# A change to a kernel

A Trainium2 kernel in raw Bass. Each change is traced through the code before it is run; then its result is given, and at the end why.

## The inputs

From the reference program:

~~~python
kernel_name = 'mk_vit_tower_d1_tok_img768_r4_f00210'
~~~

The reference program's inputs, by name, type and shape:

~~~text
x: float32 [16, 3, 64, 64]
L0_tok_W0: float32 [64, 48]
L0_tok_b0: float32 [64]
L0_tok_W1: float32 [64, 192]
L0_tok_b1: float32 [64]
L0_tok_W2: float32 [64, 768]
L0_tok_b2: float32 [64]
L0_tok_Wf: float32 [192, 192]
L0_tok_bf: float32 [192]
L0_tok_idx0: int32 [4096]
L0_tok_idx1: int32 [1024]
L0_tok_idx2: int32 [256]
L0_attn_W_attn: float32 [192, 576]
L0_attn_b_attn: float32 [576]
L0_attn_W_proj: float32 [192, 192]
L0_attn_b_proj: float32 [192]
L0_ffn_weights_in: float32 [21, 192]
L0_ffn_weights_out: float32 [21, 192]
~~~

## The kernel

This version passes the check below. Parts that the changes do not touch are left out, as marked.

~~~python
import concourse.bass as bass
from concourse import mybir
from contextlib import ExitStack
B, CH, IMG = 16, 3, 64
GP, EMB = 16, 64
D = 3 * EMB
S = IMG * IMG // GP
P = 128
TT = S // P
NT = B * TT
H, HS = 12, 16
HALF = D // 2
# ... lines 13 to 19 stand in the diff
KM = KQ + 2
G = 3
HG = H // G
SU = 9
SCALE = 0.25
class Image:
    def __init__(self, pair, off):
        self.pair, self.off = pair, off
        number = off if isinstance(pair, int) else None
        self.first, self.second, self.late, self.last = number == 0, number == 1, number == B - 2, number == B - 1
    def __add__(self, n):
        return Image(self.pair, self.off + n)
    def __sub__(self, n):
        return Image(self.pair, self.off - n)
# ... lines 34 to 40 stand in the diff
    ACT = mybir.ActivationFunctionType
    AX = mybir.AxisListType
    ctx = ExitStack()
    with ctx:
        def sb(name, shape, dt=fp32):
            return ctx.enter_context(nc.sbuf_tensor(name, shape, dt))
        def sem(name):
            return ctx.enter_context(nc.semaphore(name))
        ID = sb("ID", [P, P])
        CARRY = sb("CARRY", [1, 2])
        IDB = sb("IDB", [P, P], bf16)
        MASKQ = sb("MASKQ", [P, 4, P], bf16)
        W0S = sb("W0S", [EMB, GP * F0])
        W1S = sb("W1S", [HALF, 2, EMB])
        W2S = sb("W2S", [F2, GP, EMB])
# ... lines 56 to 63 stand in the diff
        BV = sb("BV", [P, D])
        BP = sb("BP", [P, D])
        I0 = sb("I0", [P, TT * GP], i32)
        I1 = sb("I1", [P, GP // 2], i32)
# ... lines 68 to 70 left out
        HT = sb("HT", [P, NT, D])
        ST = sb("ST", [P, NT, 6])
        MV = sb("MV", [P, NT, 2])
        VE = sb("VE", [P, NT])
        SD = sb("SD", [P, NT])
        RSTD = sb("RSTD", [P, NT])
        NMR = sb("NMR", [P, NT])
        XN = sb("XN", [P, TT, D])
        XNT = sb("XNT", [HALF, 2, S])
        PART = [sb(f"PART{i}", [HALF, 4, S], bf16) for i in range(PARTS)]
        RES = sb("RES", [HALF, 4, S])
# ... lines 82 to 85 left out
        MP = sb("MP", [P, G, TT, 2, HG], bf16)
        MT = sb("MT", [2 * HG, G, S], bf16)
        OT = sb("OT", [P, 3, S])
        RC = sb("RC", [P, TT, H])
        ON = sb("ON", [P, TT, D])
        ONT = sb("ONT", [HALF, 2, S])
# ... lines 92 to 98 stand in the diff
            G1 = tok("G1", [P, GP // 2, B * F1])
            G2 = tok("G2", [P, 2, B * F2])
            G0R = tok("G0R", [P, TT, B, GP * F0])
            G1R = tok("G1R", [P, B, HALF])
            G1T = tok("G1T", [HALF, 2, B, T1])
            G2T = tok("G2T", [F2, GP, B, T2])
            E1 = tok("E1", [EMB, B * T1])
            E2 = tok("E2", [EMB, B * T2])
# ... lines 107 to 122 stand in the diff
        g2_in, g1_in = sem("g2_in"), sem("g1_in")
        g1r_ok, g0r_ok = sem("g1r_ok"), sem("g0r_ok")
        g0_in = [sem(f"g0_in{t}") for t in range(TT)]
        pe_a, pe_d = sem("pe_a"), sem("pe_d")
        act_a, dve_d = sem("act_a"), sem("dve_d")
        va_init = sem("va_init")
        stat, var_ok, sd_ok, rstd_ok, nmr_ok = sem("stat"), sem("var_ok"), sem("sd_ok"), sem("rstd_ok"), sem("nmr_ok")
        xn_ok, xt_ps, xnt_ok, qk_ps, p0_ok, r_ok, p1_ok, p2_ok = [
            sem(n) for n in ("xn_ok", "xt_ps", "xnt_ok", "qk_ps", "p0_ok", "r_ok", "p1_ok", "p2_ok")]
        stored, stacked = [sem(f"stored_{w}") for w in "qk"], sem("stacked")
        v_ps, v_ok = sem("v_ps"), sem("v_ok")
        s_ps, max_ok, mh_ok, mp_ok, mt_ps, mt_ok = [
            sem(n) for n in ("s_ps", "max_ok", "mh_ok", "mp_ok", "mt_ps", "mt_ok")]
# ... lines 136 to 152 stand in the diff
        def _(sp):
            for t, src in ((I2, ix2), (I1, ix1), (I0, ix0)):
                sp.dma_start(t[:, :], src).then_inc(ld_idx, 16)
            sp.dma_start(ID[:, :], identf).then_inc(ld_const, 16)
            sp.dma_start(W2S[:, :, :], w2t.rearrange("(g f) e -> f g e", g=GP)).then_inc(ld_const, 16)
            sp.dma_start(W1S[:, :, :], w1t.rearrange("(g f) e -> f g e", g=2)).then_inc(ld_const, 16)
            sp.dma_start(WFS[:, :, :], wft.rearrange("(l e) o -> e l o", l=3)).then_inc(ld_const, 16)
            sp.dma_start(W0S[:, :], w0).then_inc(ld_const, 16)
            sp.dma_start(BC[:, :], bcol).then_inc(ld_const, 16)
            for t, src in ((BFB, bf), (BV, bv), (BP, bp)):
                sp.dma_start(t[:, :], src.rearrange("(a n) -> a n", a=1).broadcast_to([P, D])).then_inc(ld_const, 16)
            sp.dma_start(LH[GP * F0:P, :, :].rearrange("k (b t) n -> k b (t n)", b=B),
                         interp.rearrange("k (a n) -> k a n", a=1).broadcast_to([T2 + T1, B, S])).then_inc(ld_interp, 16)
            sp.dma_start(BQK[:, :], bqk).then_inc(ld_const, 16)
            sp.dma_start(WA[:, :, :], wa.rearrange("(k p) n -> p k n", k=2)).then_inc(ld_const, 16)
# ... lines 168 to 173 stand in the diff
            for b in range(B):
                r = (b % 8) * T2
                sp.dma_start(RH[GP * F0:GP * F0 + T2, b, :], Z2[r:r + T2, b // 8, :]).then_inc(ld_z2, 16)
            def step(b, par, has_front, has_own=True):
                def fixed(value):
                    return value if isinstance(value, int) else sp.snap(value)
                f = b + 1
                image, half, whole = fixed(f.count(1)), fixed(f.count(2, 1)), fixed(f.count(2, 2))
                in_dram = fixed(f.count(16 * PARTS, 16 * PARTS))
                in_rows = [fixed(b.count(G, g + 1)) for g in range(G)] if has_own else None
                view = parts[bass.ds(image, 1), :, :, :, :].rearrange("a n (w m) p s -> (a n) w (m p s)", w=2) if has_front else None
                def store(w, n):
                    if has_front:
                        sp.wait_ge((p0_ok, p1_ok, p2_ok)[n], half if w == 0 else whole)
                        sp.dma_start(parts[bass.ds(image, 1), n, 2 * w:2 * w + 2, :, :].rearrange("a m p s -> p (a m) s"),
                                     PART[n][:, 2 * w:2 * w + 2, :]).then_inc(stored[w], 16)
                def load(w, dst):
                    if has_front:
                        sp.wait_ge(stored[w], in_dram)
# ... lines 193 to 198 left out
                def maxima(g):
                    if has_own:
                        sp.wait_ge(mt_ok, in_rows[g])
# ... lines 202 to 222 left out
            for k in range(NT // 4):
                sp.wait_ge(o_ok, 2 * k + 2)
                sp.dma_start(out[4 * k * P:(4 * k + 4) * P, :].rearrange("(t p) d -> p t d", p=P),
                             OUTS[:, 2 * (k % 2):2 * (k % 2) + 2, :].rearrange("p a (t d) -> p (a t) d", d=D)).then_inc(out_ok[k % 2], 16)
            for n in range(2):
                sp.wait_ge(out_ok[n], 16 * (NT // 8))
        @block.gpsimd
        def _(pool):
# ... lines 231 to 239 left out
            for i in range(2):
                pool.memset(VA[i][:, :, :, HS:32], 0.0).then_inc(va_init, 1)
            pool.wait_ge(va_init, 2)
            for i in range(2):
                pool.memset(VA[i][:, :, :, HS:HS + 1], 1.0).then_inc(va_init, 1)
                pool.wait_ge(va_init, 3 + 2 * i)
# ... lines 246 to 253 stand in the diff
                                   ALU.subtract).then_inc(p2_ok, 1)
            def causal(b, g, own):
                n = 2 * g + own
                if not (b.first and n == 0):
                    pool.wait_ge(carried, b.count(6, n))
                pool.wait_ge(exp_ok, b.count(SU, 3 * g + 2 + own))
                pool.tensor_tensor(CARRY[:, 1:2], CARRY[:, 0:1], CARRY[:, 0:1], ALU.add).then_inc(carried, 1)
# ... lines 261 to 282 left out
                step(Image(i, 0), True, True)
                step(Image(i, 1), True, True)
            step(Image(0, B - 2), True, True)
# ... lines 286 to 291 stand in the diff
            job = 0
            def a_bank():
                return BANK[job % 4]
            for b in range(B):
                act.wait_ge(pe_a, job + 1)
                nc.scalar.copy(G2T[:, :, b, :], a_bank()[0:F2, 0:2 * P].rearrange("f (g t) -> f g t", t=T2)).then_inc(act_a, 1)
# ... lines 298 to 302 left out
            nc.scalar.copy(Z2[:, :, :], a_bank()[:, 0:2 * D].rearrange("p (a d) -> p a d", a=2)).then_inc(act_a, 1)
# ... lines 304 to 309 left out
            nc.scalar.copy(RH[0:GP * F0, :, :], C0[:, :].rearrange("p (a d) -> p a d", a=1).broadcast_to([GP * F0, B, D])).then_inc(act_a, 1)
# ... lines 311 to 317 left out
            act.wait_ge(var_ok, 1)
            nc.scalar.activation(SD[:, :], VE[:, :], ACT.Sqrt).then_inc(sd_ok, 1)
            def front(b):
                act.wait_ge(xt_ps, b.count(1, 1))
                nc.scalar.copy(XNT[:, :, :], BANK[MB][0:HALF, :].rearrange("p (k s) -> p k s", k=2)).then_inc(xnt_ok, 1)
            def first_part(b, w):
                act.wait_ge(qk_ps, b.count(2, w + 1))
                if not b.first:
                    act.wait_ge(stored[w], b.count(16 * PARTS))
# ... lines 327 to 330 left out
            def middle(b, w):
                act.wait_ge(r_ok, b.count(2, w + 1))
                nc.scalar.copy(PART[1][:, 2 * w:2 * w + 2, :], RES[:, 2 * w:2 * w + 2, :]).then_inc(p1_ok, 1)
            def outputs_t(b):
                act.wait_ge(t2_ps, b.count(1, 1))
                nc.scalar.copy(ONT[:, :, :], BANK[MA][0:HALF, :].rearrange("p (k s) -> p k s", k=2)).then_inc(ont_ok, 1)
            def out_group(b, late):
                if not b.first and not late:
                    act.wait_ge(t1_ps, b.count(2))
                if late:
                    act.wait_ge(av_ps, b.count(3, 3))
                    nc.scalar.copy(OT[:, 2, :], BANK[O_BANK[1]][:, 0:S]).then_inc(ot_ok, 1)
                else:
                    act.wait_ge(av_ps, b.count(3, 2))
                    nc.scalar.copy(OT[:, 0:2, :], BANK[O_BANK[0]][:, :].rearrange("p (g s) -> p g s", g=2)).then_inc(ot_ok, 1)
            def exp(b, par, v):
                act.wait_ge(st_ps, b.count(SU, v + 1))
                if not b.first and v % 3 == 0:
                    act.wait_ge(av_ps, (b - 1).count(3, v // 3 + 1))
                nc.scalar.activation(PT[:, v, :], BANK[T_BANK[(SU * par + v) % 2]][:, :], ACT.Exp, scale=SCALE).then_inc(exp_ok, 1)
            def maxima(b, g):
                act.wait_ge(mt_ps, b.count(G, g + 1))
                bank = MA if g == 0 else MB
                nc.scalar.copy(MT[:, g, :], BANK[bank][0:2 * HG, 0:S // 2].bitcast(bf16)).then_inc(mt_ok, 1)
            def step(b, par, has_ahead, has_front, has_back, has_old):
# ... lines 356 to 382 left out
                exp(b, par, 5)
# ... lines 384 to 391 left out
            with act.Fori(1, B // 2 - 1) as i:
                step(Image(i, 0), 0, True, True, True, True)
                step(Image(i, 1), 1, True, True, True, True)
# ... lines 395 to 419 stand in the diff
            job = 0
            def d_bank():
                return BANK[4 + job % 4]
            dve.wait_ge(g1_in, 16 * (GP // 2))
            nc.vector.tensor_copy(G1R[:, :, :].rearrange("p b (g f) -> p g b f", f=F1), G1[:, :, :].rearrange("p g (b f) -> p g b f", f=F1)).then_inc(g1r_ok, 1)
            for q in range(4):
                dve.wait_ge(pe_d, job + 1)
                nc.vector.tensor_copy(G1T[:, :, 4 * q:4 * q + 4, :],
                                      d_bank()[0:HALF, :].rearrange("p (b g t) -> p g b t", b=4, g=2)).then_inc(dve_d, 1)
                job += 1
            dve.wait_ge(pe_d, job + 1)
            nc.vector.tensor_tensor(CB[:, :], d_bank()[:, 0:D], BFB[:, :], ALU.add).then_inc(dve_d, 1)
# ... lines 432 to 436 left out
            for q in range(B // 2):
                dve.wait_ge(pe_d, job + 1)
                nc.vector.tensor_tensor(RH[T1:P, 2 * q:2 * q + 2, :], d_bank()[T1:P, 0:2 * D].rearrange("p (b d) -> p b d", b=2),
                                        CB[T1:P, :].rearrange("p (a d) -> p a d", a=1).broadcast_to([T1, 2, D]), ALU.add).then_inc(dve_d, 1)
                job += 1
            done = 0
            for t in range(TT):
# ... lines 444 to 446 left out
                for q in range(B // 2):
                    dve.wait_ge(pe_d, job + 1)
                    view = HT[:, :, :].rearrange("p (b t) d -> p b t d", t=TT)[:, 2 * q:2 * q + 2, t, :]
# ... lines 450 to 452 left out
                    for b in (2 * q, 2 * q + 1):
                        nc.vector.bn_stats(ST[:, TT * b + t, :], HT[:, TT * b + t, :]).then_inc(stat, 1)
                        done += 1
# ... lines 456 to 469 stand in the diff
                    dve.wait_ge(xt_ps, b.count(1))
                for t in range(TT):
                    k = b.count(TT, t)
                    ins = nc.vector.tensor_scalar(XN[:, t, :], HT[:, bass.ds(k, 1), :].rearrange("p a d -> p (a d)"),
                                                  RSTD[:, bass.ds(k, 1)], NMR[:, bass.ds(k, 1)], ALU.mult, ALU.add)
                ins.then_inc(xn_ok, 1)
            def row_max(b, par, u):
                dve.wait_ge(s_ps, b.count(SU, u + 1))
                if u % 3 == 0 and not b.first:
                    dve.wait_ge(mp_ok, (b - 1).count(G, u // 3 + 1))
                bank = BANK[S_BANK[(SU * par + u) % 2]]
                g, r = u // 3, u % 3
                if r == 0:
                    nc.vector.reduce_max(MX[:, 0, HG * g:HG * (g + 1)], bank[:, :].rearrange("p (h k) -> p h k", h=4), AX.X).then_inc(max_ok, 1)
                else:
                    nc.vector.reduce_max(MX[:, 1, HG * g + 2 * r - 2:HG * g + 2 * r], bank[:, :].rearrange("p (h k) -> p h k", h=2), AX.X).then_inc(max_ok, 1)
# ... lines 486 to 501 left out
            def normalise(b, t):
                dve.wait_ge(t1_ps, b.count(2, t + 1))
                o = BANK[T1_BANK[t]][:, 0:3 * P].rearrange("p (h c) -> p h c", h=H)
                nc.vector.reciprocal(RC[:, t, :], o[:, :, HS]).then_inc(rc_ok, 1)
                dve.wait_ge(rc_ok, b.count(2, t + 1))
                nc.vector.tensor_tensor(ON[:, t, :].rearrange("p (h c) -> p h c", h=H), o[:, :, 0:HS],
                                        RC[:, t, :].rearrange("p (h a) -> p h a", a=1).broadcast_to([P, H, HS]), ALU.mult).then_inc(on_ok, 1)
            def minus_max(b, g):
                dve.wait_ge(max_ok, b.count(SU, 3 * g + 3))
                if not b.first:
                    dve.wait_ge(mt_ps, (b - 1).count(G, g + 1))
                mx = MX[:, :, HG * g:HG * (g + 1)]
                nc.vector.tensor_scalar(MP[:, g, :, 0, :], mx, -1.0, None, ALU.mult).then_inc(mh_ok, 1)
                dve.wait_ge(mh_ok, b.count(G, g + 1))
                nc.vector.scalar_tensor_tensor(MP[:, g, :, 1, :], mx, -1.0, MP[:, g, :, 0, :], ALU.mult, ALU.subtract).then_inc(mp_ok, 1)
            def residual(b):
                dve.wait_ge(pj_ps, b.count(1, 1))
                hv = HT[:, bass.ds(b.count(TT), TT), :]
                nc.vector.tensor_tensor(H2[:, :, :], BANK[MA][:, 0:2 * D].rearrange("p (t d) -> p t d", t=2), hv, ALU.add).then_inc(h2_ok, 1)
            def residual_bias(b):
                hv = HT[:, bass.ds(b.count(TT), TT), :]
                dve.wait_ge(h2_ok, b.count(2, 1))
                nc.vector.tensor_tensor(H2[:, :, :], H2[:, :, :], BP[:, :].rearrange("p (a d) -> p a d", a=1).broadcast_to([P, 2, D]),
                                        ALU.add).then_inc(h2_ok, 1)
                dve.wait_ge(h2_ok, b.count(2, 2))
                for t in range(TT):
                    nc.vector.bn_stats(ST2[:, t, :], H2[:, t, :]).then_inc(st2_ok, 1)
                dve.wait_ge(st2_ok, b.count(2, 2))
                nc.vector.tensor_scalar(hv, H2[:, :, :], 1.0, None, ALU.mult)
                for t in range(TT):
                    nc.vector.bn_aggr(MV2[:, t, :], ST2[:, t, :]).then_inc(mv2_ok, 1)
                dve.wait_ge(mv2_ok, b.count(2, 2))
                nc.vector.tensor_scalar(MV[:, bass.ds(b.count(TT), TT), :], MV2[:, :, :], 1.0, None, ALU.mult).then_inc(mvh_ok, 1)
            def step(b, par, has_ahead, has_front, has_back, has_old):
# ... lines 536 to 549 left out
                if has_back:
                    normalise(b - 1, 0)
                    normalise(b - 1, 1)
# ... lines 553 to 560 left out
                if has_old:
                    residual_bias(b - 2)
            dve.wait_ge(nmr_ok, 1)
            norm(Image(0, 0))
            rest(Image(0, 0), 0)
# ... lines 566 to 571 stand in the diff
                step(Image(i, 0), 0, True, True, True, True)
# ... lines 573 to 628 stand in the diff
            ja, jd = 0, 0
            def a_bank():
                if ja >= 4:
                    pe.wait_ge(act_a, ja - 3 + (1 if ja >= 20 + 4 else 0))
                return BANK[ja % 4]
            def d_bank():
                if jd >= 4:
                    pe.wait_ge(dve_d, jd - 3)
                return BANK[4 + jd % 4]
            pe.wait_ge(g2_in, 32)
            for b in range(B):
                bank = a_bank()
                for g in range(2):
                    ins = nc.tensor.transpose(bank[0:F2, g * P:(g + 1) * P], G2[:, g, b * F2:(b + 1) * F2], ID[:, :])
# ... lines 643 to 664 left out
            nc.tensor.matmul(d_bank()[:, 0:D], BC[:, 0:1].broadcast_to([EMB, P]), WFS[:, 0, :], start=True, stop=True).then_inc(pe_d, 1)
# ... lines 666 to 717 left out
            def qk(b, w):
                pe.wait_ge(xnt_ok, b.count(1, 1))
                if w == 0 and not (b.first or b.second):
                    pe.wait_ge(mt_ok, (b - 2).count(G, G))
# ... lines 722 to 728 left out
            def v_proj(b):
                if b.first:
                    pe.wait_ge(r_ok, 2)
                else:
                    pe.wait_ge(mt_ok, (b - 1).count(G, 2))
# ... lines 734 to 738 left out
            def scores(b, par, u):
                n = SU * par + u
                if b.first:
                    if u >= 2:
                        pe.wait_ge(max_ok, u - 1)
                else:
                    pe.wait_ge(max_ok, b.count(SU, u - 1))
                bank = BANK[S_BANK[n % 2]]
                g, r = u // 3, u % 3
                if r == 0:
# ... lines 749 to 751 left out
                    nc.tensor.matmul(bank[:, :], IDB[:, :], MASKQ[:, :, :].rearrange("p a k -> p (a k)"), start=False, stop=True).then_inc(s_ps, 1)
# ... lines 753 to 758 left out
            def max_t(b, g, has_ahead=False):
                pe.wait_ge(mp_ok, b.count(G, g + 1))
# ... lines 761 to 770 left out
                if g > 0 and b.last:
                    pe.wait_ge(mt_ok, b.count(G, 0 if g == 1 else 2))
# ... lines 773 to 776 left out
            def scores_t(b, par, v):
                if b.first:
                    if v >= 2:
                        pe.wait_ge(exp_ok, v - 1)
                else:
                    pe.wait_ge(exp_ok, b.count(SU, v - 1))
                bank = BANK[T_BANK[(SU * par + v) % 2]]
                g, r = v // 3, v % 3
                if r == 0:
                    pe.wait_ge(m_in, b.count(G * 16, 16 * (g + 1)))
# ... lines 787 to 795 left out
            def weighted(b, par, g):
                pe.wait_ge(cut_ok, b.count(SU, 3 * g + 3))
                if g == 0 and not b.first:
                    pe.wait_ge(ot_ok, (b - 1).count(2, 1))
                if g == 2 and not b.first:
                    pe.wait_ge(on_ok, b.count(2))
# ... lines 802 to 812 left out
            def out_t(b, t):
                pe.wait_ge(ot_ok, b.count(2, 2))
                if t == 1:
                    pass
                elif b.first:
                    pe.wait_ge(mt_ok, b.count(G, G + 1))
                else:
                    pe.wait_ge(h2_ok, (b - 1).count(2, 1))
# ... lines 821 to 823 left out
            def on_t(b):
                pe.wait_ge(on_ok, b.count(2, 2))
# ... lines 826 to 829 left out
            def project(b):
                pe.wait_ge(ont_ok, b.count(1, 1))
                if not b.last and not b.late:
                    pe.wait_ge(mt_ok, b.count(G, 2 * G + 1))
# ... lines 834 to 893 left out
            last = Image(0, B - 1)
            scores_t(last, 1, 6)
            scores_t(last, 1, 7)
            weighted(last, 1, 1)
# ... lines 898 to 942 stand in the diff
    lo = np.floor(pos).astype(np.int32)
    hi = np.minimum(lo + 1, length - 1)
    w = (pos - lo).astype(np.float32)
    m = np.zeros((length, S), np.float32)
    np.add.at(m, (lo, np.arange(S)), np.float32(1) - w)
    np.add.at(m, (hi, np.arange(S)), w)
    return m
def kernel(x, L0_tok_W0, L0_tok_b0, L0_tok_W1, L0_tok_b1, L0_tok_W2, L0_tok_b2, L0_tok_Wf, L0_tok_bf,
           L0_tok_idx0, L0_tok_idx1, L0_tok_idx2, L0_attn_W_attn, L0_attn_b_attn, L0_attn_W_proj, L0_attn_b_proj,
           L0_ffn_weights_in, L0_ffn_weights_out):
    import numpy as np
    import concourse.bacc as bacc
    from concourse.bass_utils import run_bass_kernel_spmd
    x = np.asarray(x)
    def patches(p):
        h = IMG // p
        t = x.reshape(B, CH, h, p, h, p).transpose(2, 4, 0, 3, 5, 1)
        return t.reshape(h * h, B * p * p * CH)
    def by_width(a):
# ... lines 962 to 967 stand in the diff
    masked = np.float32(-2.0 ** 126)
    arrays = {
        "x0": patches(1), "x1": patches(2), "x2": patches(4),
# ... lines 971 to 973 left out
        "w0": np.asarray(L0_tok_W0), "w1t": np.asarray(L0_tok_W1).T, "w2t": np.asarray(L0_tok_W2).T,
        "wft": np.asarray(L0_tok_Wf).T, "bcol": np.stack([np.asarray(v) for v in (L0_tok_b0, L0_tok_b1, L0_tok_b2)], 1),
        "bf": np.asarray(L0_tok_bf),
# ... lines 977 to 984 stand in the diff
    }
    arrays = {n: np.ascontiguousarray(a) for n, a in arrays.items()}
    nc = bacc.Bacc("TRN2", target_bir_lowering=False, num_devices=1)
    args = [nc.dram_tensor(n, a.shape, mybir.dt.from_np(a.dtype), kind="ExternalInput").ap() for n, a in arrays.items()]
    out = nc.dram_tensor("out", (B * S, D), mybir.dt.float32, kind="ExternalOutput").ap()
    parts = nc.dram_tensor("parts", (B, PARTS, 4, HALF, S), mybir.dt.bfloat16, kind="Internal").ap()
# ... lines 991 to 993 left out
~~~

## The check

Each version is built for the chip and then run in the instruction-level simulator with its race detector on. The run must end, and the outputs must be finite and agree with the reference within bounds. A version can fail by a data race, a semaphore race, a deadlock, NaN or inf, wrong values, a read of memory that it has not written, or a refusal by the build. The simulator fills memory that was never written with NaN and refuses most reads of bytes that still belong to an earlier tile. The race detector takes semaphore waits and drains, with what follows from them, as order. Queue order serves between TensorE's matmuls and transposes, except in the row-tile case below; on another engine it does not order a compute instruction's write after an earlier compute instruction's read, whatever the distance. It also counts as data races, when nothing orders them, two engines on one PSUM bank and 32-partition quadrant, reads included; two matmuls from different row tiles of one tiling mode into one bank and quadrant; and two Pool instructions in which different Q7 cores both read or both write the same 16 partitions, the cores being counted from each operand's start partition. A wait on an engine's compute instruction covers its earlier compute instructions. Most reads of SBUF or PSUM bytes last written under another tensor's name are refused, padding included.

## Change 1, to the kernel above

~~~diff
--- before.py
+++ after.py
@@ -13,7 +13,11 @@
 F0, F1, F2 = CH, 4 * CH, 16 * CH
 T1, T2 = S // 4, S // 16
 NODES = 21
-NCO = 32
+NP = 32
+QD = 4
+NQ = NT // QD
+NH = NT // 2
+KO = 6 * NODES
 EPS = 1e-5
 PARTS = 3
 KQ = 6 * HS
@@ -34,7 +38,7 @@
     def count(self, per, more=0):
         return self.pair * (2 * per) + (self.off * per + more)
 def vit_tower_kernel(nc, x0, x1, x2, ix0, ix1, ix2, w0, w1t, w2t, wft, bcol, bf,
-                     wa, bqk, bv, wp, bp, wint, wext, identf, identb, maskq, interp,
+                     wa, bqk, bv, wp, bp, wint, wext, sel, identf, identb, maskq, interp,
                      out, parts):
     fp32, bf16, i32 = mybir.dt.float32, mybir.dt.bfloat16, mybir.dt.int32
     ALU = mybir.AluOpType
@@ -56,8 +60,9 @@
         WFS = sb("WFS", [EMB, 3, D])
         WA = sb("WA", [HALF, 2, 3 * D])
         WP = sb("WP", [HALF, 2, D])
-        WIN = sb("WIN", [HALF, 2, NODES])
-        WEX = sb("WEX", [NCO, D])
+        WIN = sb("WIN", [HALF, 2, NP])
+        SEL = sb("SEL", [KO, PARTS])
+        W6 = sb("W6", [KO, D], bf16)
         BC = sb("BC", [EMB, 3])
         BFB = sb("BFB", [P, D])
         BQK = sb("BQK", [HALF, 4])
@@ -92,7 +97,6 @@
         H2 = sb("H2", [P, TT, D])
         MV2 = sb("MV2", [P, TT, 2])
         ST2 = sb("ST2", [P, TT, 6])
-        CO = sb("CO", [P, NT, NCO])
         with ExitStack() as early:
             tok = lambda name, shape, dt=fp32: early.enter_context(nc.sbuf_tensor(name, shape, dt))
             G0 = tok("G0", [P, TT, GP, B * F0])
@@ -107,16 +111,24 @@
             Z2 = tok("Z2", [P, 2, D])
             LH = tok("LH", [P, NT, P])
             RH = tok("RH", [P, B, D])
+        WEX = sb("WEX", [KO, D])
+        WR = sb("WR", [KO, D])
+        WPART = sb("WPART", [KO, PARTS, D], bf16)
         PT = sb("PT", [P, SU, 512])
-        X2 = sb("X2", [P, 4, D])
-        X2T = [sb(f"X2T{i}", [HALF, 2, P]) for i in range(4)]
-        LG = sb("LG", [P, NT, NODES])
+        X2 = sb("X2", [P, 2 * QD, D])
+        X2T = [sb(f"X2T{i}", [HALF, 2, QD * P]) for i in range(2)]
+        LGT = sb("LGT", [P, P])
+        LG = sb("LG", [P, NT, NP])
         GE = sb("GE", [P, NT, NODES])
         SG = sb("SG", [P, NT, NODES])
         NS = sb("NS", [P, NT, NODES])
         RE = sb("RE", [P, NT, 22])
         QQ = sb("QQ", [P, NT, 10])
-        COT = [sb(f"COT{i}", [NCO, P]) for i in range(4)]
+        QE = sb("QE", [P, NT, 12])
+        CO = sb("CO", [P, NT, NODES])
+        CR = sb("CR", [P, NT, NODES])
+        C6 = sb("C6", [P, NT, KO], bf16)
+        COT = [sb(f"COT{i}", [KO, QD * P], bf16) for i in range(2)]
         OUTS = sb("OUTS", [P, 4, 2 * D])
         BANK = [ctx.enter_context(nc.psum_tensor(f"bank{i}", [P, 512], fp32)) for i in range(8)]
         ld_idx, ld_const, ld_interp, ld_z2 = sem("ld_idx"), sem("ld_const"), sem("ld_interp"), sem("ld_z2")
@@ -136,17 +148,20 @@
         st_ps, exp_ok, av_ps, ot_ok, m_in, cut_ok, carried = [sem(n) for n in ("st_ps", "exp_ok", "av_ps", "ot_ok", "m_in", "cut_ok", "carried")]
         t1_ps, rc_ok, on_ok, t2_ps, ont_ok, pj_ps, h2_ok = [
             sem(n) for n in ("t1_ps", "rc_ok", "on_ok", "t2_ps", "ont_ok", "pj_ps", "h2_ok")]
+        w6_ok, x2p_ok, lgt_ok, lt_ps, ch_ok, cr_ok, cm_ok, c6_ok = [
+            sem(n) for n in ("w6_ok", "x2p_ok", "lgt_ok", "lt_ps", "ch_ok", "cr_ok", "cm_ok", "c6_ok")]
         st2_ok, mv2_ok, mvh_ok = sem("st2_ok"), sem("mv2_ok"), sem("mvh_ok")
         x2_ok, x2t_ps, x2t_ok, lg_ps, lg_ok, ge_ok, tree = [
             sem(n) for n in ("x2_ok", "x2t_ps", "x2t_ok", "lg_ps", "lg_ok", "ge_ok", "tree")]
         co_ok, cot_ps, cot_ok, o_ps, o_ok = [
             sem(n) for n in ("co_ok", "cot_ps", "cot_ok", "o_ps", "o_ok")]
         out_ok = [sem(f"out_ok{n}") for n in range(2)]
-        N_CONST = 16
+        N_CONST = 17
         S_BANK = [0, 1]
         T_BANK = [2, 3]
         O_BANK = [4, 5]
         MA, MB = 6, 7
+        OUT_BANK = [2, 3, 6, 7]
         T1_BANK = [MA, O_BANK[1]]
         block = ctx.enter_context(nc.Block())
         @block.sync
@@ -168,6 +183,7 @@
             sp.dma_start(WP[:, :, :], wp.rearrange("(k p) n -> p k n", k=2)).then_inc(ld_const, 16)
             sp.dma_start(WIN[:, :, :], wint.rearrange("(k p) n -> p k n", k=2)).then_inc(ld_const, 16)
             sp.dma_start(WEX[:, :], wext).then_inc(ld_const, 16)
+            sp.dma_start(SEL[:, :], sel).then_inc(ld_const, 16)
             sp.dma_start(IDB[:, :], identb).then_inc(ld_const, 16)
             sp.dma_start(MASKQ[:, :, :], maskq.rearrange("q (a k) -> q a k", a=1).broadcast_to([P, 4, P])).then_inc(ld_const, 16)
             sp.wait_ge(act_a, 18)
@@ -246,8 +262,7 @@
                 pool.memset(KS[i][KQ:KM, :, :], 1.0).then_inc(va_init, 1)
                 pool.wait_ge(va_init, 4 + 2 * i)
             pool.memset(CARRY[:, :], 0.0).then_inc(va_init, 1)
-            pool.memset(CO[:, :, 0:1], 0.0).then_inc(va_init, 1)
-            pool.wait_ge(va_init, 8)
+            pool.wait_ge(va_init, 7)
             def low(b, w):
                 pool.wait_ge(p1_ok, b.count(2, w + 1))
                 pool.tensor_tensor(PART[2][:, 2 * w:2 * w + 2, :], RES[:, 2 * w:2 * w + 2, :], PART[1][:, 2 * w:2 * w + 2, :],
@@ -286,6 +301,13 @@
             step(Image(0, B - 1), False, True)
             causal(Image(0, B - 1), 2, 0)
             causal(Image(0, B - 1), 2, 1)
+            for k in range(NQ):
+                pool.wait_ge(nmr_ok, 2 if k < NQ - 1 else 3)
+                if k >= 2:
+                    pool.wait_ge(x2t_ps, k - 1)
+                for j in range(QD * k + 2, QD * k + 4):
+                    ins = nc.gpsimd.tensor_scalar(X2[:, j % (2 * QD), :], HT[:, j, :], RSTD[:, j:j + 1], NMR[:, j:j + 1], ALU.mult, ALU.add)
+                ins.then_inc(x2p_ok, 1)
         @block.scalar
         def _(act):
             act.wait_ge(ld_const, 16 * N_CONST)
@@ -395,25 +417,64 @@
             step(Image(0, B - 2), 0, False, True, True, True)
             step(Image(0, B - 1), 1, False, False, True, True)
             last = Image(0, B - 1)
-            for v in range(6, 9):
-                exp(last, 1, v)
+            exp(last, 1, 6)
+            exp(last, 1, 7)
             out_group(last, False)
+            exp(last, 1, 8)
+            act.wait_ge(var_ok, 2)
+            lim = NT - QD
+            nc.scalar.activation(SD[:, 0:lim], VE[:, 0:lim], ACT.Sqrt).then_inc(sd_ok, 1)
             out_group(last, True)
+            def tokens_t(k):
+                act.wait_ge(x2t_ps, k + 1)
+                if k >= 2:
+                    act.wait_ge(lg_ps, k - 1)
+                for c in range(2):
+                    nc.scalar.copy(X2T[k % 2][:, c, :], BANK[2 * (k % 2) + c][0:HALF, :]).then_inc(x2t_ok, 1)
+            def logits_t(k):
+                act.wait_ge(lg_ps, k + 1)
+                if k >= 1:
+                    act.wait_ge(lt_ps, k)
+                nc.scalar.copy(LGT[:, :], BANK[MB][:, 0:P]).then_inc(lgt_ok, 1)
+            def gelu(u):
+                act.wait_ge(lg_ok, u + 1)
+                rows = slice(u * NH, (u + 1) * NH)
+                nc.scalar.activation(GE[:, rows, :], LG[:, rows, 0:NODES], ACT.Gelu).then_inc(ge_ok, 1)
+            def coefficient_parts(u):
+                rows = slice(u * NH, (u + 1) * NH)
+                act.wait_ge(co_ok, u + 1)
+                nc.scalar.copy(C6[:, rows, 0:3 * NODES].rearrange("p t (a n) -> p t a n", a=3),
+                               CO[:, rows, :].rearrange("p t (a n) -> p t a n", a=1).broadcast_to([P, NH, 3, NODES])).then_inc(ch_ok, 1)
+                act.wait_ge(cr_ok, u + 1)
+                nc.scalar.copy(C6[:, rows, 3 * NODES:5 * NODES].rearrange("p t (a n) -> p t a n", a=2),
+                               CR[:, rows, :].rearrange("p t (a n) -> p t a n", a=1).broadcast_to([P, NH, 2, NODES])).then_inc(cm_ok, 1)
+            def coefficients_t(k):
+                act.wait_ge(cot_ps, k + 1)
+                if k >= 2:
+                    act.wait_ge(o_ps, 2 * (k - 1))
+                nc.scalar.copy(COT[k % 2][:, :], BANK[k % 2][0:KO, 0:QD * P // 2].bitcast(bf16)).then_inc(cot_ok, 1)
+            tokens_t(0)
+            tokens_t(1)
+            logits_t(0)
             outputs_t(last)
-            act.wait_ge(var_ok, 2)
-            nc.scalar.activation(SD[:, :], VE[:, :], ACT.Sqrt).then_inc(sd_ok, 1)
-            for k in range(NT):
-                act.wait_ge(x2t_ps, k + 1)
-                if k >= 4:
-                    act.wait_ge(lg_ps, k - 3)
-                nc.scalar.copy(X2T[k % 4][:, :, :], BANK[k % 2][0:HALF, 0:2 * P].rearrange("p (k s) -> p k s", k=2)).then_inc(x2t_ok, 1)
-            act.wait_ge(lg_ok, NT // 8)
-            nc.scalar.activation(GE[:, :, :], LG[:, :, :], ACT.Gelu).then_inc(ge_ok, 1)
-            for k in range(NT):
-                act.wait_ge(cot_ps, k + 1)
-                if k >= 4:
-                    act.wait_ge(o_ps, (k - 4) // 2 + 1)
-                nc.scalar.copy(COT[k % 4][:, :], BANK[k % 2][0:NCO, 0:P]).then_inc(cot_ok, 1)
+            for k in range(2, NQ - 1):
+                tokens_t(k)
+                logits_t(k - 1)
+            logits_t(NQ - 2)
+            act.wait_ge(var_ok, 3)
+            nc.scalar.activation(SD[:, lim:NT], VE[:, lim:NT], ACT.Sqrt).then_inc(sd_ok, 1)
+            gelu(0)
+            tokens_t(NQ - 1)
+            logits_t(NQ - 1)
+            coefficient_parts(0)
+            coefficients_t(0)
+            coefficients_t(1)
+            gelu(1)
+            coefficients_t(2)
+            coefficients_t(3)
+            coefficient_parts(1)
+            for k in range(NQ // 2, NQ):
+                coefficients_t(k)
         @block.vector
         def _(dve):
             dve.wait_ge(ld_const, 16 * N_CONST)
@@ -456,14 +517,16 @@
             dve.wait_ge(stat, NT)
             for k in range(NT):
                 nc.vector.bn_aggr(MV[:, k, :], ST[:, k, :]).then_inc(stat, 1)
-            def rstd(round_):
-                nc.vector.tensor_scalar(VE[:, :], MV[:, :, 1], EPS, None, ALU.add).then_inc(var_ok, 1)
+            def variances(lo, hi):
+                nc.vector.tensor_scalar(VE[:, lo:hi], MV[:, lo:hi, 1], EPS, None, ALU.add).then_inc(var_ok, 1)
+            def rstd(round_, lo, hi):
                 dve.wait_ge(sd_ok, round_)
-                nc.vector.reciprocal(RSTD[:, :], SD[:, :]).then_inc(rstd_ok, 1)
+                nc.vector.reciprocal(RSTD[:, lo:hi], SD[:, lo:hi]).then_inc(rstd_ok, 1)
                 dve.wait_ge(rstd_ok, round_)
-                nc.vector.scalar_tensor_tensor(NMR[:, :], MV[:, :, 0], -1.0, RSTD[:, :], ALU.mult, ALU.mult).then_inc(nmr_ok, 1)
+                nc.vector.scalar_tensor_tensor(NMR[:, lo:hi], MV[:, lo:hi, 0], -1.0, RSTD[:, lo:hi], ALU.mult, ALU.mult).then_inc(nmr_ok, 1)
             dve.wait_ge(stat, 2 * NT)
-            rstd(1)
+            variances(0, NT)
+            rstd(1, 0, NT)
             dve.wait_ge(va_init, 6)
             def norm(b):
                 if not b.first:
@@ -566,6 +629,18 @@
             rest(Image(0, 0), 1)
             values(Image(0, 0), 0)
             norm(Image(0, 1))
+            nc.vector.tensor_copy(WPART[:, 0, :], WEX[:, :]).then_inc(w6_ok, 1)
+            dve.wait_ge(w6_ok, 1)
+            nc.vector.tensor_tensor(WR[:, :], WEX[:, :], WPART[:, 0, :], ALU.subtract).then_inc(w6_ok, 1)
+            dve.wait_ge(w6_ok, 2)
+            nc.vector.tensor_copy(WPART[:, 1, :], WR[:, :]).then_inc(w6_ok, 1)
+            dve.wait_ge(w6_ok, 3)
+            nc.vector.tensor_tensor(WPART[:, 2, :], WR[:, :], WPART[:, 1, :], ALU.subtract).then_inc(w6_ok, 1)
+            dve.wait_ge(w6_ok, 4)
+            nc.vector.tensor_scalar(W6[:, :], WPART[:, 0, :], SEL[:, 0:1], None, ALU.mult).then_inc(w6_ok, 1)
+            for n in range(1, PARTS):
+                dve.wait_ge(w6_ok, 4 + n)
+                nc.vector.scalar_tensor_tensor(W6[:, :], WPART[:, n, :], SEL[:, n:n + 1], W6[:, :], ALU.mult, ALU.add).then_inc(w6_ok, 1)
             step(Image(0, 0), 0, True, True, False, False)
             step(Image(0, 1), 1, True, True, True, False)
             with dve.Fori(1, B // 2 - 1) as i:
@@ -573,56 +648,84 @@
                 step(Image(i, 1), 1, True, True, True, True)
             step(Image(0, B - 2), 0, False, True, True, True)
             step(Image(0, B - 1), 1, False, False, True, True)
+            dve.wait_ge(mvh_ok, B - 2)
+            lim = NT - QD
+            variances(0, lim)
             residual(Image(0, B - 2))
             residual_bias(Image(0, B - 2))
-            normalise(Image(0, B - 1), 0)
-            normalise(Image(0, B - 1), 1)
-            residual(Image(0, B - 1))
-            residual_bias(Image(0, B - 1))
-            dve.wait_ge(mvh_ok, B)
-            rstd(2)
-            dve.wait_ge(nmr_ok, 2)
-            for k in range(NT):
-                if k >= 4:
-                    dve.wait_ge(x2t_ps, k - 3)
-                nc.vector.tensor_scalar(X2[:, k % 4, :], HT[:, k, :], RSTD[:, k:k + 1], NMR[:, k:k + 1], ALU.mult, ALU.add).then_inc(x2_ok, 1)
-                if k % 8 == 7 and k > 8:
-                    g = k // 8 - 1
-                    dve.wait_ge(lg_ps, 8 * (g + 1))
-                    nc.vector.tensor_copy(LG[:, 8 * g:8 * g + 8, :], BANK[4 + g % 2][:, 0:8 * NODES].rearrange("p (t n) -> p t n", t=8)).then_inc(lg_ok, 1)
-            g = NT // 8 - 1
-            dve.wait_ge(lg_ps, NT)
-            nc.vector.tensor_copy(LG[:, 8 * g:8 * g + 8, :], BANK[4 + g % 2][:, 0:8 * NODES].rearrange("p (t n) -> p t n", t=8)).then_inc(lg_ok, 1)
+            rstd(2, 0, lim)
+            def norm2(k):
+                dve.wait_ge(nmr_ok, 2 if k < NQ - 1 else 3)
+                if k >= 2:
+                    dve.wait_ge(x2t_ps, k - 1)
+                for j in range(QD * k, QD * k + 2):
+                    ins = nc.vector.tensor_scalar(X2[:, j % (2 * QD), :], HT[:, j, :], RSTD[:, j:j + 1], NMR[:, j:j + 1], ALU.mult, ALU.add)
+                ins.then_inc(x2_ok, 1)
             links = [0]
             def link(ins):
                 links[0] += 1
                 ins.then_inc(tree, 1)
                 dve.wait_ge(tree, links[0])
-            dve.wait_ge(lg_ok, NT // 8)
-            nc.vector.tensor_scalar(SG[:, :, :], LG[:, :, :], 0.0, None, ALU.is_gt).then_inc(tree, 1)
-            nc.vector.tensor_scalar(NS[:, :, :], LG[:, :, :], 0.0, None, ALU.is_le).then_inc(tree, 1)
-            links[0] += 2
-            link(nc.vector.memset(RE[:, :, 0:1], 1.0))
-            for lo, hi in ((0, 1), (1, 3), (3, 7), (7, 10)):
-                kids = RE[:, :, 2 * lo + 1:2 * hi + 1].rearrange("p t (n c) -> p t n c", c=2)
-                nc.vector.tensor_tensor(kids[:, :, :, 0], RE[:, :, lo:hi], NS[:, :, lo:hi], ALU.mult).then_inc(tree, 1)
-                links[0] += 1
-                link(nc.vector.tensor_tensor(kids[:, :, :, 1], RE[:, :, lo:hi], SG[:, :, lo:hi], ALU.mult))
-            link(nc.vector.reduce_sum(RE[:, :, 21:22].rearrange("p t a -> p (t a)"), RE[:, :, 15:20], AX.X))
-            link(nc.vector.tensor_scalar(RE[:, :, 20:21], RE[:, :, 21:22], -1.0, 6.0, ALU.mult, ALU.add))
-            dve.wait_ge(ge_ok, 1)
-            nc.vector.tensor_tensor(CO[:, :, 21:32], RE[:, :, 10:21], GE[:, :, 10:21], ALU.mult).then_inc(tree, 1)
-            links[0] += 1
-            link(nc.vector.tensor_tensor(QQ[:, :, :], RE[:, :, 0:10], GE[:, :, 0:10], ALU.mult))
-            kids = CO[:, :, 1:21].rearrange("p t (n c) -> p t n c", c=2)
-            nc.vector.tensor_tensor(kids[:, :, :, 0], QQ[:, :, :], NS[:, :, 0:10], ALU.mult).then_inc(co_ok, 1)
-            nc.vector.tensor_tensor(kids[:, :, :, 1], QQ[:, :, :], SG[:, :, 0:10], ALU.mult).then_inc(co_ok, 1)
-            for k in range(NT // 2):
-                dve.wait_ge(o_ps, k + 1)
-                if k >= 4:
-                    dve.wait_ge(out_ok[k // 2 % 2], 16 * (k // 4))
-                nc.vector.tensor_tensor(OUTS[:, k % 4, :], BANK[4 + k % 2][:, 0:2 * D], HT[:, 2 * k:2 * k + 2, :].rearrange("p t d -> p (t d)"),
-                                        ALU.add).then_inc(o_ok, 1)
+            def walk(u):
+                rows = slice(u * NH, (u + 1) * NH)
+                dve.wait_ge(lt_ps, (u + 1) * NQ // 2)
+                nc.vector.tensor_copy(LG[:, rows, :], BANK[O_BANK[u]][:, :].rearrange("p (t n) -> p t n", t=NH)).then_inc(lg_ok, 1)
+                dve.wait_ge(lg_ok, u + 1)
+                nc.vector.tensor_scalar(SG[:, rows, :], LG[:, rows, 0:NODES], 0.0, None, ALU.is_gt).then_inc(tree, 1)
+                nc.vector.tensor_scalar(NS[:, rows, :], LG[:, rows, 0:NODES], 0.0, None, ALU.is_le).then_inc(tree, 1)
+                links[0] += 2
+                link(nc.vector.memset(RE[:, rows, 0:1], 1.0))
+                for lo, hi in ((0, 1), (1, 3), (3, 7), (7, 10)):
+                    kids = RE[:, rows, 2 * lo + 1:2 * hi + 1].rearrange("p t (n c) -> p t n c", c=2)
+                    nc.vector.tensor_tensor(kids[:, :, :, 0], RE[:, rows, lo:hi], NS[:, rows, lo:hi], ALU.mult).then_inc(tree, 1)
+                    links[0] += 1
+                    link(nc.vector.tensor_tensor(kids[:, :, :, 1], RE[:, rows, lo:hi], SG[:, rows, lo:hi], ALU.mult))
+                link(nc.vector.reduce_sum(RE[:, rows, 21:22].rearrange("p t a -> p (t a)"), RE[:, rows, 15:20], AX.X))
+                link(nc.vector.tensor_scalar(RE[:, rows, 20:21], RE[:, rows, 21:22], -1.0, 6.0, ALU.mult, ALU.add))
+            def coefficients(u):
+                rows = slice(u * NH, (u + 1) * NH)
+                dve.wait_ge(ge_ok, u + 1)
+                nc.vector.tensor_tensor(QE[:, rows, 0:11], RE[:, rows, 10:21], GE[:, rows, 10:21], ALU.mult).then_inc(tree, 1)
+                nc.vector.memset(CO[:, rows, 0:1], 0.0).then_inc(tree, 1)
+                links[0] += 2
+                link(nc.vector.tensor_tensor(QQ[:, rows, :], RE[:, rows, 0:10], GE[:, rows, 0:10], ALU.mult))
+                nc.vector.tensor_tensor(QE[:, rows, 11:12], QQ[:, rows, 9:10], SG[:, rows, 9:10], ALU.mult).then_inc(tree, 1)
+                kids = CO[:, rows, 1:21].rearrange("p t (n c) -> p t n c", c=2)
+                nc.vector.tensor_tensor(kids[:, :, :, 0], QQ[:, rows, :], NS[:, rows, 0:10], ALU.mult).then_inc(tree, 1)
+                links[0] += 2
+                link(nc.vector.tensor_tensor(kids[:, :, 0:9, 1], QQ[:, rows, 0:9], SG[:, rows, 0:9], ALU.mult))
+                nc.vector.reduce_sum(CO[:, rows, 20:21].rearrange("p t a -> p (t a)"), QE[:, rows, :], AX.X).then_inc(co_ok, 1)
+                dve.wait_ge(ch_ok, u + 1)
+                nc.vector.tensor_tensor(CR[:, rows, :], CO[:, rows, :], C6[:, rows, 0:NODES], ALU.subtract).then_inc(cr_ok, 1)
+                dve.wait_ge(cm_ok, u + 1)
+                nc.vector.tensor_tensor(C6[:, rows, 5 * NODES:], CR[:, rows, :], C6[:, rows, 3 * NODES:4 * NODES], ALU.subtract).then_inc(c6_ok, 1)
+            def output(k):
+                for j in range(2 * k, 2 * k + 2):
+                    dve.wait_ge(o_ps, j + 1)
+                    if j >= 4:
+                        dve.wait_ge(out_ok[j // 2 % 2], 16 * (j // 4))
+                    nc.vector.tensor_tensor(OUTS[:, j % 4, :], BANK[OUT_BANK[j % 4]][:, 0:2 * D], HT[:, 2 * j:2 * j + 2, :].rearrange("p t d -> p (t d)"),
+                                            ALU.add).then_inc(o_ok, 1)
+            norm2(0)
+            normalise(Image(0, B - 1), 0)
+            normalise(Image(0, B - 1), 1)
+            norm2(1)
+            norm2(2)
+            residual(Image(0, B - 1))
+            residual_bias(Image(0, B - 1))
+            dve.wait_ge(mvh_ok, B)
+            variances(lim, NT)
+            for k in range(3, 6):
+                norm2(k)
+            walk(0)
+            norm2(NQ - 2)
+            rstd(3, lim, NT)
+            norm2(NQ - 1)
+            coefficients(0)
+            walk(1)
+            coefficients(1)
+            for k in range(NQ):
+                output(k)
         @block.tensor
         def _(pe):
             pe.wait_ge(ld_const, 16 * N_CONST)
@@ -898,45 +1001,87 @@
             scores_t(last, 1, 8)
             project(Image(0, B - 2))
             weighted(last, 1, 2)
+            def tokens_t(k):
+                pe.wait_ge(x2_ok, k + 1)
+                pe.wait_ge(x2p_ok, k + 1)
+                if k == 0:
+                    pe.wait_ge(max_ok, SU * B)
+                elif k == 1:
+                    pe.wait_ge(exp_ok, SU * B)
+                else:
+                    pe.wait_ge(x2t_ok, 2 * (k - 1))
+                for c in range(2):
+                    for j in range(QD):
+                        ins = nc.tensor.transpose(BANK[2 * (k % 2) + c][0:HALF, j * P:(j + 1) * P],
+                                                  X2[:, (QD * k + j) % (2 * QD), c * HALF:(c + 1) * HALF], ID[:, :])
+                ins.then_inc(x2t_ps, 1)
+            def logits(k):
+                pe.wait_ge(x2t_ok, 2 * (k + 1))
+                if k == 0:
+                    pe.wait_ge(mt_ok, G * B)
+                else:
+                    pe.wait_ge(lgt_ok, k)
+                for c in range(2):
+                    for j in range(QD):
+                        ins = nc.tensor.matmul(BANK[MB][NP * j:NP * (j + 1), 0:P], WIN[:, c, :], X2T[k % 2][:, c, j * P:(j + 1) * P],
+                                               start=c == 0, stop=c == 1, skip_group_check=True)
+                ins.then_inc(lg_ps, 1)
+            def logits_back(k):
+                pe.wait_ge(lgt_ok, k + 1)
+                u = k // (NQ // 2)
+                if k % (NQ // 2) == 0:
+                    if u == 0:
+                        pe.wait_ge(ot_ok, 2 * B - 1)
+                    else:
+                        pe.wait_ge(on_ok, 2 * B)
+                c = k % (NQ // 2) * P
+                nc.tensor.transpose(BANK[O_BANK[u]][:, c:c + P], LGT[:, :], ID[:, :]).then_inc(lt_ps, 1)
+            tokens_t(0)
             out_t(last, 0)
             out_t(last, 1)
+            tokens_t(1)
+            logits(0)
             on_t(last)
+            tokens_t(2)
             project(last)
-            def logits(k):
-                pe.wait_ge(x2t_ok, k + 1)
-                if k % 8 == 0 and k >= 16:
-                    pe.wait_ge(lg_ok, k // 8 - 1)
-                for c in range(2):
-                    ins = nc.tensor.matmul(BANK[4 + (k // 8) % 2][:, (k % 8) * NODES:(k % 8 + 1) * NODES], X2T[k % 4][:, c, :], WIN[:, c, :],
-                                           start=c == 0, stop=c == 1)
-                ins.then_inc(lg_ps, 1)
-            for k in range(NT):
-                pe.wait_ge(x2_ok, k + 1)
-                if k >= 2:
-                    pe.wait_ge(x2t_ok, k - 1)
-                for c in range(2):
-                    ins = nc.tensor.transpose(BANK[k % 2][0:HALF, c * P:(c + 1) * P], X2[:, k % 4, c * HALF:(c + 1) * HALF], ID[:, :])
-                ins.then_inc(x2t_ps, 1)
-                if k >= 1:
-                    logits(k - 1)
-            logits(NT - 1)
+            logits_back(0)
+            logits(1)
+            for k in range(3, NQ):
+                tokens_t(k)
+                logits_back(k - 2)
+                logits(k - 1)
+            logits_back(NQ - 2)
+            logits(NQ - 1)
+            logits_back(NQ - 1)
+            def coefficients_t(k):
+                pe.wait_ge(c6_ok, k // (NQ // 2) + 1)
+                if k == 0:
+                    pe.wait_ge(x2t_ok, 2 * NQ)
+                elif k >= 2:
+                    pe.wait_ge(cot_ok, k - 1)
+                for j in range(QD):
+                    ins = nc.tensor.transpose(BANK[k % 2][0:KO, j * P // 2:(j + 1) * P // 2].bitcast(bf16), C6[:, QD * k + j, :], IDB[:, :])
+                ins.then_inc(cot_ps, 1)
             def output(k):
                 pe.wait_ge(cot_ok, k + 1)
-                if k % 2 == 0 and k >= 4:
-                    pe.wait_ge(o_ok, k // 2 - 1)
-                ins = nc.tensor.matmul(BANK[4 + (k // 2) % 2][:, (k % 2) * D:(k % 2 + 1) * D], COT[k % 4][:, :], WEX[:, :], start=True, stop=True)
-                if k % 2:
+                for i in range(2):
+                    j = 2 * k + i
+                    if j == 2:
+                        pe.wait_ge(h2_ok, 2 * B)
+                    elif j == 3:
+                        pe.wait_ge(lgt_ok, NQ)
+                    elif j >= 4:
+                        pe.wait_ge(o_ok, j - 3)
+                    for t in range(2):
+                        ins = nc.tensor.matmul(BANK[OUT_BANK[j % 4]][:, t * D:(t + 1) * D],
+                                               COT[k % 2][:, (2 * i + t) * P:(2 * i + t + 1) * P], W6[:, :], start=True, stop=True)
                     ins.then_inc(o_ps, 1)
-            pe.wait_ge(co_ok, 2)
-            pe.wait_ge(lg_ok, NT // 8)
-            pe.wait_ge(va_init, 8)
-            for k in range(NT):
-                if k >= 2:
-                    pe.wait_ge(cot_ok, k - 1)
-                nc.tensor.transpose(BANK[k % 2][0:NCO, 0:P], CO[:, k, :], ID[:, :]).then_inc(cot_ps, 1)
-                if k >= 1:
+            pe.wait_ge(w6_ok, 4 + PARTS)
+            for k in range(NQ):
+                coefficients_t(k)
+                if k:
                     output(k - 1)
-            output(NT - 1)
+            output(NQ - 1)
 def _interp(length):
     import numpy as np
     pos = np.clip((np.arange(S, dtype=np.float32) + np.float32(0.5)) * np.float32(length / S) - np.float32(0.5), 0, length - 1)
@@ -962,6 +1107,7 @@
         return a.reshape(a.shape[:-1] + (2, H, HS)).swapaxes(-1, -2).reshape(a.shape)
     w_attn, b_attn = np.asarray(L0_attn_W_attn), np.asarray(L0_attn_b_attn)
     i0, i1, i2 = (np.asarray(i) for i in (L0_tok_idx0, L0_tok_idx1, L0_tok_idx2))
+    win = np.asarray(L0_ffn_weights_in)
     wout = np.asarray(L0_ffn_weights_out)
     bf16 = mybir.dt.np(mybir.dt.bfloat16)
     tri = np.tril(np.ones((P, P), bool))
@@ -977,8 +1123,9 @@
         "wa": np.concatenate([by_width(w_attn[:, :2 * D]), w_attn[:, 2 * D:]], 1), "bqk": by_width(b_attn[:2 * D]).reshape(4, HALF).T,
         "bv": b_attn[2 * D:],
         "wp": np.asarray(L0_attn_W_proj), "bp": np.asarray(L0_attn_b_proj),
-        "wint": np.asarray(L0_ffn_weights_in).T,
-        "wext": wout[np.array(list(range(NODES)) + [NODES - 1] * (NCO - NODES))],
+        "wint": np.concatenate([win, np.zeros((NP - NODES, D), np.float32)]).T,
+        "wext": np.concatenate([wout] * 6),
+        "sel": np.repeat(np.eye(PARTS, dtype=np.float32)[[0, 1, 2, 0, 1, 0]], NODES, 0),
         "identf": np.eye(P, dtype=np.float32), "identb": np.eye(P, dtype=np.float32).astype(bf16),
         "maskq": np.where(tri, np.float32(0), masked).astype(bf16),
         "interp": np.concatenate([_interp(T2), _interp(T1)]),
~~~

### Trace

1. Hunks in order.
- Constants: NP=32, QD=4, NQ=NT/QD=8, NH=16, KO=126; NCO goes.
- Signature: `sel` is added.
- Persistent SBUF: WIN widens to NP, SEL and W6 are new, and WEX leaves this list.
- CO leaves the place before `early`. After the `early` block come WEX, WR, WPART, X2 with 8 slots, two X2T, LGT, LG, QE, CO, CR, C6 and two COT.
- Semaphores: w6_ok, x2p_ok, lgt_ok, lt_ps, ch_ok, cr_ok, cm_ok, c6_ok. N_CONST becomes 17; OUT_BANK = [2,3,6,7].
- SP: one SEL load is added.
- Pool: the CO memset goes (va_init wait 8 to 7); half of each X2 group is added at the tail.
- ScalarE tail: rewritten as tokens_t, logits_t, gelu, coefficient_parts, coefficients_t, with split Sqrt.
- VectorE: `variances` and `rstd` take ranges; WEX is split into W6; the tail is rewritten.
- TensorE: the tail works in groups of four tiles.
- Host: wint is padded, wext is repeated six times, sel is new.

2. Counts and shapes. ld_const gains one load, so 16 becomes 17. va_init loses the CO memset and the Pool wait falls from 8 to 7; the removed PE wait for 8 went with it. SEL is [126,3], from 6×21 rows; wext has 126 rows if wout has 21. These agree.

3. Moved tensor WEX: who else owns its bytes? `WEX = sb("WEX", [KO, D])` stands at the indentation of `with ExitStack() as early:`, after its body. The `tok` tensors are entered on `early`, so leaving that block frees their SBUF space, and the next `sb` calls take it. The first tensor in `early` is G0, [P, 2, 16, 48] fp32, 6144 bytes per partition. WEX needs 192×4 = 768 bytes, the first allocation after the release, so it falls on the start of G0. WR (768 bytes) and WPART (3×192×2 = 1152 bytes) follow, also within G0's 6144.

4. When are those bytes written? WR and WPART are first written by VectorE after `norm(Image(0, 1))`, when the tokenizer is done. WEX is different: `sp.dma_start(WEX[:, :], wext).then_inc(ld_const, 16)` is unchanged context, still among the constant loads at the head of the SP stream, before `sp.wait_ge(act_a, 18)`. No wait precedes it in the printed SP lines. So WEX is loaded at kernel start, into the space in which the tokenizer gathers G0.

5. Is the WEX load ordered against the fill of G0? G0 is filled through the g0_in semaphores; the Pool lines that issue it (231 to 239) are left out. The index loads have their own semaphore, ld_idx, counted apart from ld_const, which suggests that the gathers wait on ld_idx only. The Trainium skill's DMA page says that nothing orders DMAs across the 16 engines and that only a completion semaphore gives order. A Pool wait on ld_idx says nothing about the WEX load, which increments ld_const. ScalarE, VectorE and TensorE do wait for all of ld_const, but none of them is shown to gate the G0 fill. DMA writes then meet on 768 bytes in 126 partitions with no order.

6. Could the kernel survive if the omitted lines did wait on ld_const? Then G0's data would land over WEX, and `nc.vector.tensor_copy(WPART[:, 0, :], WEX[:, :])` would read bytes last written under G0's name, which is refused. If WEX landed last instead, the read of G0 that feeds G0R would meet WEX bytes. No order of the two saves it; the forms differ between a race and a refused read.

7. Tail order, DVE against PE at the start. tokens_t(0) needs norm2(0) and Pool's k=0 half, both gated by nmr_ok 2. normalise(last) needs out_t, which PE issues after tokens_t(0). project(last) comes after tokens_t(2), whose x2_ok 3 is given by norm2(2), ahead of `residual(Image(0, B - 1))`. This part moves.

8. Tail order near the last group. VectorE issues `rstd(3, lim, NT)` and then `norm2(NQ - 1)`; rstd(3) waits sd_ok 3. ScalarE issues that third Sqrt after `logits_t(NQ - 2)`, which waits lg_ps ≥ 7. On PE lg_ps reaches 1 with logits(0), 2 with logits(1), and in `for k in range(3, NQ)` trip k gives logits(k-1); the seventh, logits(6), comes in trip k=7 after `tokens_t(7)`. tokens_t(7) waits x2_ok 8, which only norm2(7) gives, and that follows rstd(3). The chain closes: PE tokens_t(7), DVE rstd(3), ACT Sqrt, ACT logits_t(6), PE logits(6) behind tokens_t(7). Every schedule that gets this far stops here.

9. Other new operands. Logit matmuls write partitions 32j to 32j+31 of bank 7 with K = 96 from partition 0: four column tiles of one bank in disjoint quadrants. Pool's tensor_scalar uses only SBUF. X2 slots (4k+j)%8 are reused behind x2t_ps k-1 on both writers. COT's PSUM source is 256 fp32 words seen as 512 bf16, four 128-wide transposes, even runs. W6 accumulates behind w6_ok 5 and 6, and PE waits for 7. C6 columns 63 to 104 come from CR behind cr_ok, and 105 to 125 behind cm_ok. These close.

10. Weighing. Two independent faults stand: the WEX load onto G0's bytes at the very start, and the cycle around tokens_t(7) near the end. The first is met microseconds into the run, long before the tail. Its likely form is two unordered DMA writes to the same SBUF bytes; a refused read of WEX or G0 is the second form, and the hang the third. The forecast is a data race.

Verdict before the run: it fails with a data race (chance of passing: 2 in 100).

### Result

The version failed with a data race.

~~~text
RaceCondition: Single-core race (core 0)
WRITE(WEX) without proper synchronization with prior op WRITE(G0) that updates g0_in0 to 16, but this WRITE only waited on g0_in0 >= 0. Both are SDMA packets (numbered per (queue, engine) ring, over the whole run, in the order their producers registered them): prior is packets on SWDGE queue 0 (qPoolDynamic) engines 0,1,2,3,4,5,6,7,8,9,10,11,12,13,14,15 (#10 on engine 0); current is packets on HWDGE queue of SP (qSPDynamicHW) engines 0,1,2,3,4,5,6,7,8,9,10,11,12,13 (#17 on engine 0): different DMA queues, and nothing but a waited semaphore orders packets across queues. Remedy: wait the earlier [cut]
Prior Instruction I-390 :  PL DMACopy out=[dt.float32@G0_set:[[1536, 128], [1, 48]]] in=[dt.float32@x0_set:[[48, 4096], [1, 48]], dt.int32@I0_set:[[32, 128], [1, 1]], R[Pool_last_index_388]] queue=qPoolDynamic mode=Copy oob_is_err=True cce_op=AluOpType.bypass single_packet=False ant_dge_precooked=False  update:S[g0_in0]+=16
Current Instruction I-69 :  SP DMACopy out=[dt.float32@WEX_set:[[192, 126], [1, 192]]] in=[dt.float32@wext_set:[[192, 126], [1, 192]]] queue=qSPDynamicHW mode=Copy oob_is_err=True cce_op=AluOpType.bypass single_packet=False ant_dge_precooked=True  update:S[ld_const]+=16
~~~

## Trying a fix

Steps 3 to 5 found it: the WEX load I-69 waits on g0_in0 >= 0 only, against the G0 gather I-390, which updates g0_in0 to 16. WEX needs bytes outside `early`. Step 8's cycle stands behind; the third Sqrt must precede `logits_t(NQ - 2)`. The message's remedy is cut.

~~~diff
--- before.py
+++ after.py
@@ -62,4 +62,5 @@
         WP = sb("WP", [HALF, 2, D])
         WIN = sb("WIN", [HALF, 2, NP])
+        WEX = sb("WEX", [KO, D])
         SEL = sb("SEL", [KO, PARTS])
         W6 = sb("W6", [KO, D], bf16)
@@ -112,5 +113,4 @@
             LH = tok("LH", [P, NT, P])
             RH = tok("RH", [P, B, D])
-        WEX = sb("WEX", [KO, D])
         WR = sb("WR", [KO, D])
         WPART = sb("WPART", [KO, PARTS, D], bf16)
@@ -461,7 +461,7 @@
                 tokens_t(k)
                 logits_t(k - 1)
-            logits_t(NQ - 2)
             act.wait_ge(var_ok, 3)
             nc.scalar.activation(SD[:, lim:NT], VE[:, lim:NT], ACT.Sqrt).then_inc(sd_ok, 1)
+            logits_t(NQ - 2)
             gelu(0)
             tokens_t(NQ - 1)
~~~

WEX again owns its bytes from the start; its 768 bytes per partition equal the old WEX, and CO's 4096 left that region. The third Sqrt needs only var_ok 3, given before norm2(3), so rstd(3), norm2(7) and tokens_t(7) can proceed, then logits(6) and logits_t(6). The later waits for COT and the output banks trace without a cycle. The remaining risk is a bank or ordering fault in left-out lines, which weighs less than these two closed faults. Chance of passing: 85 in 100.

The patched version passed the check.

The run confirms both edits together, not run on a chip; no run tested the `Sqrt` move alone. The patch cures the race. It gives up sharing `WEX`'s 768 bytes per partition with the tokenizer and puts the copy in `logits_t(NQ - 2)` behind the third `Sqrt`. "must precede" is too strong: TensorE could instead issue both `logits_back(NQ - 3)` and `logits(NQ - 2)` before `tokens_t(NQ - 1)`. Moving `logits(NQ - 2)` alone would leave `logits_t(NQ - 2)` waiting for `lt_ps` 6, which `logits_back(NQ - 3)` gives. Nor must `WEX` lie outside the bytes of `early`: it could keep them if its load waited for the last read of `G0`, with a semaphore of its own in place of `ld_const` and behind the other constant loads and the `Z2` loads in the SP stream.

## Why change 1 failed

The deciding rule is in the Trainium skill's DMA page: nothing orders DMAs across the 16 engines, and only a waited completion semaphore does. Before the change `WEX` was allocated ahead of `early`, so its bytes were its own and the early load needed no wait.

For the second fault, an in-order stream must not wait for work that depends on a signal which the same stream gives only after that wait; the old tail computed every `Sqrt` before its first token copy.

A chip would be harmed as well (not run): the split reads `WEX` only after the tokenizer, so a gather that lands last spoils weights, and a `WEX` load that lands last spoils gathered pixels unless `G0` has already been read.

The trace in hindsight. Steps 3 to 5 decided the run, and their sizes recount correctly. Step 5 leaned on omitted Pool lines for how `G0` is filled; the message settles that by showing the gather on qPoolDynamic, with no order to the load. Step 6 goes too far in "No order of the two saves it": a `WEX` load that waits for the last read of `G0` would be safe in the shared bytes.

Step 8's cycle is real by the code, though no run reached it. In the patched version the third `Sqrt` stands ahead of `logits_t(NQ - 2)`, so `norm2(7)` no longer depends on `logits(6)`; the passing run fits that reading but does not test it alone.

To carry over. When a buffer's allocation moves behind a closed allocation scope, list the first write to it: a load left at the start of the kernel can then land in bytes that the scope's tensors are still using.
